# A change to a kernel

A Trainium2 kernel in raw Bass. Each change is traced through the code before it is run; then its result is given, and at the end why.

## The inputs

From the reference program:

~~~python
kernel_name = 'mk_prb_d2_jaxref_r8_f5b2c4'
~~~

The reference program's inputs, by name, type and shape:

~~~text
L0_attn_x: float32 [16, 256, 128]
L0_attn_Wq: float32 [128, 128]
L0_attn_Wk: float32 [128, 128]
L0_attn_Wv: float32 [128, 128]
L0_attn_Wo: float32 [128, 128]
L0_ffn_Wg: float32 [128, 8]
L0_ffn_bg: float32 [8]
L0_ffn_W1: float32 [8, 128, 512]
L0_ffn_b1: float32 [8, 512]
L0_ffn_W2: float32 [8, 512, 128]
L0_ffn_b2: float32 [8, 128]
L1_attn_w_qkv: float32 [128, 384]
L1_attn_w_proj: float32 [128, 128]
L1_attn_b_proj: float32 [128]
L1_ffn_W_r: float32 [128, 128]
L1_ffn_W_k: float32 [128, 128]
L1_ffn_W_v: float32 [128, 128]
L1_ffn_mu_r: float32 [128]
L1_ffn_mu_k: float32 [128]
~~~

## The kernel

This version passes the check below. Parts that the changes do not touch are left out, as marked.

~~~python
import functools
from contextlib import ExitStack
import numpy as np
import concourse.bass as bass
from concourse import mybir
P = 128
D = 128
H, DH = 16, 8
B, T = 16, 256
TOK = B * T
NT = TOK // P
GT = 4
NG = NT // GT
NE, HID, TOPK = 8, 512, 2
NC = HID // P
NS = TOK * TOPK // P + NE - 1
EPS_LN, EPS_DEN, EPS_GATE = 1e-5, 1e-6, 1e-8
BIG = 3.0e38
BIASP, NBIAS = NE * D, NE * D + D
CONSTS = {}
_at = 0
for _name, _n in (("ident", P), ("head_mask", P + H), ("cos", 2 * DH), ("sin", 2 * DH), ("first", NE),
# ... lines 23 to 26 left out
NCONST, NKEPT = _at, CONSTS["ones"][0]
def constant_table():
    c = np.zeros((P, NCONST), np.float32)
    row, col = np.arange(P)[:, None], np.arange(P)[None, :]
    def put(name, a):
        lo, hi = CONSTS[name]
        c[:, lo:hi] = a
    put("ident", row == col)
    put("tri_incl", row <= col)
    put("tri_excl", row < col)
# ... lines 37 to 52 left out
    put("tile_val", 2 * P * (n // (GT * TOPK) * GT + n % GT))
    return c
def build(nc, x_in, Wq, Wk, Wv, Wo, Wg, bg, W1, b1, W2, b2, w_qkv, w_proj, b_proj, W_r, W_k, W_v,
          mu_r, mu_k, consts, out):
    f32, f32r, bf16, i32 = mybir.dt.float32, mybir.dt.float32r, mybir.dt.bfloat16, mybir.dt.int32
    ALU, ACT, AX = mybir.AluOpType, mybir.ActivationFunctionType, mybir.AxisListType
    ds = bass.ds
    st = ExitStack()
    def sbuf(name, shape, dt=f32):
        return st.enter_context(nc.sbuf_tensor(name, shape, dt))
    def sem(name):
        return st.enter_context(nc.semaphore(name))
    xn_dram = nc.dram_tensor("xn_rows", (TOK, D), f32, kind="Internal").ap()
    y_dram = nc.dram_tensor("expert_rows", (TOK * TOPK + NS * P, D), f32, kind="Internal").ap()
    cst = sbuf("cst", [P, NKEPT])
    def const(name):
        lo, hi = CONSTS[name]
        return cst[:, lo:hi]
    def passing(name):
        lo, hi = CONSTS[name]
        return cq[:, lo - NKEPT:hi - NKEPT]
    ident = const("ident")
    x_sb = sbuf("x_sb", [P, NT, D])
    NB = 4
    xn = [sbuf(f"xn{p}", [P, GT, D]) for p in range(NB)]
    xT = [sbuf(f"xT{p}", [P, GT, P]) for p in range(2)]
    NQ = 3 * D + NE
    DA = D + H
    NW = 2 * D + DA
# ... lines 82 to 84 left out
    NX = 4
    w1 = [sbuf(f"w1_{n}", [P, HID]) for n in range(NX)]
    b1T = sbuf("b1T", [P, NE * NC])
    w2_sb = sbuf("w2_sb", [P, NE * NC, D])
    wT = sbuf("wT", [P, 4, P])
    w_in = sbuf("w_in", [P, NQ])
    wqkv2 = sbuf("wqkv2", [P, 3 * D])
# ... lines 92 to 137 left out
    AHEAD = 6
    xg = [sbuf(f"xg{n}", [P, D]) for n in range(NX)]
    ye = [sbuf(f"ye{n}", [P, D]) for n in range(NX)]
    xgT = [sbuf(f"xgT{n}", [P, P]) for n in range(2)]
    hidT = xT
    E9 = DH + 1
    HED = H * E9 * DH
# ... lines 145 to 147 left out
    def kept(r, p):
        return 2 if r else p
    w_raw = outer[0][:, 0:8 * P].rearrange("p (n c) -> p n c", c=P)
    tri_r = sbuf("tri_r", [P, P], f32r)
# ... lines 152 to 156 left out
    def routing(b, lo, n):
        return b[:, lo * NT * NE:(lo + n) * NT * NE]
    oh = routing(outer[1], 0, 2).rearrange("p (k a e) -> p k a e", k=TOPK, e=NE)
    lg, eqs = (routing(outer[1], n, 1).rearrange("p (a e) -> p a e", e=NE) for n in (2, 3))
# ... lines 161 to 166 left out
    hot_val = [outer[0].bitcast(bf16)[:, p * 2 * NSP * N8:(p + 1) * 2 * NSP * N8]
               .rearrange("p (m j s t) -> p m j s t", m=2, j=N8 // 2, t=2) for p in range(2)]
    sums = sbuf("sums", [P, H, E9])
    rden = sbuf("rden", [P, H])[:, :]
    def row(n):
        return r32[:, n, :]
    y_tok, yT0 = sbuf("y_tok", [P, D])[:, :], sbuf("yT0", [P, P])[:, :]
    ps_all = st.enter_context(nc.psum_tensor("banks", [P, 8 * 512], f32))
    ps = [ps_all[:, n * 512:(n + 1) * 512] for n in range(8)]
    consts_in, passing_in, wts_in, late_in = sem("consts_in"), sem("passing_in"), sem("wts_in"), sem("late_in")
    x_loaded = [sem(f"x_loaded{g}") for g in range(NG)]
    w_late_in, w_late_ps, w_late_ready = sem("w_late_in"), sem("w_late_ps"), sem("w_late_ready")
    wT_ps, wT_ready = sem("wT_ps"), sem("wT_ready")
    bias_in, bias_split, bias_rows = sem("bias_in"), sem("bias_split"), sem("bias_rows")
    small_ready, pool_const, warmed, bias_zero = sem("small_ready"), sem("pool_const"), sem("warmed"), sem("bias_zero")
    zeros_ready = sem("zeros_ready")
    ln_stats, ln_mv, ve_ready, rstd_part, shift_part, rstd_ready, xn_ready = (
        [sem(f"{name}{layer}") for layer in range(2)]
        for name in ("ln_stats", "ln_mv", "ve_ready", "rstd_part", "shift_part", "rstd_ready", "xn_ready"))
    xT_ps, xT_ready = sem("xT_ps"), sem("xT_ready")
    xn_saved = [sem(f"xn_saved{n}") for n in range(NB)]
    qkv_ps, v_raw = sem("qkv_ps"), sem("v_raw")
    route, gate_in, gate_exp, logits_read = sem("route"), sem("gate_in"), sem("gate_exp"), sem("logits_read")
    rank_in, rank_ps, starts_ready, places_ps = sem("rank_in"), sem("rank_ps"), sem("starts_ready"), sem("places_ps")
    turn_key, turn_keys, turn_ready, slots_ps = sem("turn_key"), sem("turn_keys"), sem("turn_ready"), sem("slots_ps")
    hot_ready, hot_by_tile, hot_by_row, tab_ps, exp_ps, exp_ready, idx_ready = (
        sem("hot_ready"), sem("hot_by_tile"), sem("hot_by_row"), sem("tab_ps"), sem("exp_ps"), sem("exp_ready"), sem("idx_ready"))
    rope_ready, rot_ready, rot_last, exp_part, phi_parts, phi_ready = (
        sem("rope_ready"), sem("rot_ready"), sem("rot_last"), sem("exp_part"), sem("phi_parts"), sem("phi_ready"))
    xg_in = [sem(f"xg_in{n}") for n in range(NX)]
    w1_in = [sem(f"w1_in{n}") for n in range(NX)]
    w2_in = sem("w2_in")
    xgT_ps, xgT_ready, up_ps, gelu_ready = sem("xgT_ps"), sem("xgT_ready"), sem("up_ps"), sem("gelu_ready")
    down_ps, ye_ready = sem("down_ps"), sem("ye_ready")
    ye_out = [sem(f"ye_out{n}") for n in range(NX)]
    ones_ready = sem("ones_ready")
    high_ready, low_ready = sem("high_ready"), sem("low_ready")
    outer_ready, cum_ps, cq_ready, sums_ready, y_ready = (
        sem("outer_ready"), sem("cum_ps"), sem("cq_ready"), sem("sums_ready"), sem("y_ready"))
    rden_ready, yT_ps, yT_ready, o_ps, x_attn = (
        sem("rden_ready"), sem("yT_ps"), sem("yT_ready"), sem("o_ps"), sem("x_attn"))
    ITS = NG // 2
    def from_(g, n):
        return not isinstance(g, int) or g >= n
    def till(g, n):
        return not isinstance(g, int) or g <= n
    def moments(v, layer, g, n):
        for k in range(GT):
            last = nc.vector.bn_stats(stats[n][:, k, :], x_sb[:, ds(g * GT + k, 1), :])
        last.then_inc(ln_stats[layer], 1)
        v.wait_ge(ln_stats[layer], g + 1)
        for k in range(GT):
            last = nc.vector.bn_aggr(mv[n][:, k, :], stats[n][:, k, :])
        last.then_inc(ln_mv[layer], 1)
    def deviation(pool, layer, g, n):
        pool.wait_ge(ln_mv[layer], g + 1)
        nc.gpsimd.tensor_tensor(ve[n][:, :], mv[n][:, :, 1], eps4[:, :], ALU.add).then_inc(ve_ready[layer], 1)
        pool.wait_ge(ve_ready[layer], g + 1)
        nc.gpsimd.tensor_tensor(rstd[n][:, :], ve[n][:, :], mhalf[:, :], ALU.pow).then_inc(rstd_part[layer], 1)
        pool.wait_ge(rstd_part[layer], g + 1)
        nc.gpsimd.tensor_tensor(minus[n][:, :], mv[n][:, :, 0], rstd[n][:, :], ALU.mult).then_inc(shift_part[layer], 1)
        pool.wait_ge(shift_part[layer], g + 1)
        nc.gpsimd.tensor_tensor(shift[n][:, :], zero4[:, :], minus[n][:, :], ALU.subtract).then_inc(rstd_ready[layer], 1)
    def normalise(act, layer, g, lo=0, hi=GT):
        n = g % NB
        act.wait_ge(rstd_ready[layer], g + 1)
        if g >= NB:
            if layer == 0:
                act.wait_ge(xT_ps, g - NB + 1)
                act.wait_ge(xn_saved[n], g // NB * 16)
            else:
                act.wait_ge(xT2_ps, g - NB + 1)
        for k in range(lo, hi):
            last = nc.scalar.activation(xn[n][:, k, :], x_sb[:, g * GT + k, :], ACT.Identity,
                                        scale=rstd[g][:, k:k + 1], bias=shift[g][:, k:k + 1])
        if hi == GT:
            last.then_inc(xn_ready[layer], 1)
    def keep_warm(n, bank=2):
        for _ in range(n):
            nc.tensor.matmul(ps[bank], zeros_bf[:, :], zeros_bf[:, :].unsqueeze(1).broadcast_to([P, 4, P]),
                             start=True, stop=True)
    def xT_tensor(pe, g, p):
        pe.wait_ge(xn_ready[0], g + 1)
        if from_(g, 2):
            pe.wait_ge(xT_ready, g - 1)
        for k in range(GT):
            last = nc.tensor.transpose(ps[p][:, k * P:(k + 1) * P], xn[g % NB][:, k, :], ident)
        last.then_inc(xT_ps, 1)
    NV = NQ - 2 * D
    def project1_tensor(pe, g, h, p):
        pe.wait_ge(xT_ready, g + 1)
        if g:
            pe.wait_ge(rope_ready, g * 2 + h - 1)
            pe.wait_ge(v_raw, g * 2 + h - 1)
        for t in range(2):
            k = 2 * h + t
            nc.tensor.matmul(ps[4 + h][:, t * 2 * D:(t + 1) * 2 * D], xT[p][:, k, :], w_in[:, 0:2 * D],
                             start=True, stop=True)
            last = nc.tensor.matmul(ps[6 + h][:, t * NV:(t + 1) * NV], xT[p][:, k, :], w_in[:, 2 * D:NQ],
                                    start=True, stop=True)
        last.then_inc(qkv_ps, 1)
    def xT_scalar(act, g, p):
        act.wait_ge(xT_ps, g + 1)
        if from_(g, 2):
            act.wait_ge(qkv_ps, (g - 1) * 2)
        nc.scalar.copy(xT[p][:, :, :].rearrange("p a b -> p (a b)"), ps[p]).then_inc(xT_ready, 1)
    def project1_scalar(act, g, h):
        act.wait_ge(qkv_ps, g * 2 + h + 1)
        nc.scalar.copy(qkv3[:, ds(g * GT + 2 * h, 2), 2 * D:NQ],
                       ps[6 + h][:, 0:2 * NV].rearrange("p (t c) -> p t c", t=2)).then_inc(v_raw, 1)
    def by_position(name):
        return const(name).rearrange("p (t d) -> p t d", d=DH).unsqueeze(2).broadcast_to([P, 2, 2 * H, DH])
    def rope_products(v, g, h):
        v.wait_ge(qkv_ps, g * 2 + h + 1)
        raw = ps[4 + h].rearrange("p (t h d) -> p t h d", t=2, d=DH)
        for name, a in (("cos", qkv3), ("sin", qk_exp)):
            last = nc.vector.tensor_tensor(a[:, ds(g * GT + 2 * h, 2), 0:2 * D].rearrange("p t (h d) -> p t h d", d=DH),
                                           raw, by_position(name), ALU.mult)
        last.then_inc(rope_ready, 1)
    def split_biases(pool):
        pool.wait_ge(bias_in, 16 * 5)
        nc.gpsimd.tensor_copy(bias_part[:, 0, :], bias_sp[:, :]).then_inc(bias_split, 1)
        pool.wait_ge(bias_split, 1)
        nc.gpsimd.tensor_tensor(bias_rest[:, 0, :], bias_sp[:, :], bias_part[:, 0, :], ALU.subtract).then_inc(bias_split, 1)
        pool.wait_ge(bias_split, 2)
        nc.gpsimd.tensor_copy(bias_part[:, 1, :], bias_rest[:, 0, :]).then_inc(bias_split, 1)
        pool.wait_ge(bias_split, 3)
        nc.gpsimd.tensor_tensor(bias_rest[:, 1, :], bias_rest[:, 0, :], bias_part[:, 1, :], ALU.subtract).then_inc(bias_split, 1)
        pool.wait_ge(bias_split, 4)
        nc.gpsimd.tensor_copy(bias_part[:, 2, :], bias_rest[:, 1, :]).then_inc(bias_split, 1)
    def rope_terms(g, f):
        half = DH // 2
        q = qkv3[:, ds(g * GT, GT), 0:2 * D].rearrange("p t (h d) -> p t h d", d=DH)
        e = qk_exp[:, ds(g * GT, GT), :].rearrange("p t (h d) -> p t h d", d=DH)
        return q[:, :, :, f * half:(f + 1) * half], e[:, :, :, (1 - f) * half:(2 - f) * half]
    def rope_sum(pool, g):
        pool.wait_ge(rope_ready, g * 2 + 2)
        for f in range(2):
            a, b = rope_terms(g, f)
            last = nc.gpsimd.tensor_tensor(a, a, b, ALU.add)
        last.then_inc(rot_ready, 1)
    BY_VECTOR = (NG - 2, NG - 1)
    def rope_sum_vector(v, g, f):
        v.wait_ge(rope_ready, g * 2 + 2)
        a, b = rope_terms(g, f)
        nc.vector.tensor_tensor(a, a, b, ALU.add).then_inc(rot_last, 1)
    def exp_relu(act, g):
        if g in BY_VECTOR:
            act.wait_ge(rot_last, 2 * BY_VECTOR.index(g) + 2)
        else:
            act.wait_ge(rot_ready, g + 1)
        nc.scalar.activation(qk_exp[:, ds(g * GT, GT), :], qkv3[:, ds(g * GT, GT), 0:2 * D], ACT.Exp).then_inc(exp_part, 1)
        if g < NG - 1:
            relu(act, g)
    def relu(act, g):
        act.wait_ge(exp_part, g + 1)
        q = qkv3[:, ds(g * GT, GT), 0:2 * D]
        nc.scalar.activation(q, q, ACT.Relu).then_inc(phi_parts, 1)
    CHUNKS = ((0, 24), (24, NT))
    NBLOCK = NT + NG
    BLOCKS = NBLOCK * NE
    by_group = ps[3][:, 0:BLOCKS].rearrange("p (g c) -> p g c", g=NG)
    tile_ranks, totals = by_group[:, :, 0:GT * NE], by_group[:, :, GT * NE:]
    def rank_tensor(pe, c):
# ... lines 331 to 333 left out
        if c == 0:
            pe.wait_ge(bias_zero, 1)
            nc.tensor.matmul(o, ones_bf[32:64, :], bias3[32:64, 0:BLOCKS], start=True, stop=False,
                             skip_group_check=True)
        for i in range(lo, hi):
            behind_it = i + i // GT + 1
            nc.tensor.matmul(o[:, behind_it * NE:], ones_bf[:, :],
                             m_bf[:, i, :].unsqueeze(1).broadcast_to([P, NBLOCK - behind_it, NE]),
                             start=False, stop=False, skip_group_check=True)
        nc.tensor.matmul(tile_ranks[:, lo // GT:hi // GT, :], tri_bf[:, :],
                         m_bf[:, lo:hi, :].rearrange("p (g i) e -> p g (i e)", i=GT),
                         start=False, stop=False, skip_group_check=True).then_inc(rank_ps, 1)
    def starts_tensor(pe):
        pe.wait_ge(starts_ready, 1)
        nc.tensor.matmul(ps[3][:, 0:BLOCKS], ones_bf[:, :], starts[:, :].unsqueeze(1).broadcast_to([P, NBLOCK, NE]),
                         start=False, stop=True, skip_group_check=True).then_inc(places_ps, 1)
    def turns_tensor(pe):
        pe.wait_ge(turn_key, 1)
        pe.wait_ge(v_raw, NG * 2)
        nc.tensor.matmul(ps[6][:, 0:NSP], ones_r[:, :].bitcast(f32), by_turn[:, 0, :], start=True, stop=True
                         ).then_inc(turn_keys, 1)
        keep_warm(6)
        pe.wait_ge(turn_ready, 1)
        pe.wait_ge(w_late_ready, 1)
        nc.tensor.matmul(ps[7][:, 0:NSP], row_mat[:, :], turn_hot[:, :], start=True, stop=True).then_inc(slots_ps, 1)
        nc.tensor.matmul(ps[1][0:1, 0:NSP], expert_bf[:, :], turn_hot[:, :], start=True, stop=True).then_inc(exp_ps, 1)
    READY_AT = (20, 25)
    SUMS_AT = tuple(1 + i * 33 // 16 + 2 * sum(i > n for n in READY_AT) for i in range(NT + 2))
    def gather(pool, j):
        n = j % NX
        if j >= NX:
            pool.wait_ge(xgT_ps, j - NX + 1)
        pool.indirect_dma_start(out=xg[n][:, :], out_offset=None, in_=xn_dram,
                                in_offset=bass.IndirectOffsetOnAxis(ap=slot_tok[:, j:j + 1], axis=0)
                                ).then_inc(xg_in[n], 16)
    def scatter(pool, j):
        n = j % NX
        pool.wait_ge(ye_ready, j + 1)
        pool.indirect_dma_start(out=y_dram, out_offset=bass.IndirectOffsetOnAxis(ap=slot_dst[:, j:j + 1], axis=0),
                                in_=ye[n][:, :], in_offset=None).then_inc(ye_out[n], 16)
    def slot(base, s):
        return base + s
    def load_w1(sp, base, s, e):
        j, n = slot(base, s), s % NX
        if from_(j, NX):
            sp.wait_ge(up_ps, j - NX + 1)
        sp.dma_start(w1[n][:, :], W1[ds(e, 1), :, :].rearrange("a f h -> f (a h)")).then_inc(w1_in[n], 16)
    def xg_transpose(pe, base, s):
        j, n = slot(base, s), s % NX
        pe.wait_ge(xg_in[n], (base // NX + s // NX + 1) * 16)
        if from_(j, 1):
            pe.wait_ge(xgT_ready, j)
        nc.tensor.transpose(ps[6][:, 0:P], xg[n][:, :], ident).then_inc(xgT_ps, 1)
    def up(pe, base, s):
        j, p, n = slot(base, s), s % 2, s % NX
        pe.wait_ge(w1_in[n], (base // NX + s // NX + 1) * 16)
        pe.wait_ge(xgT_ready, j + 1)
        if from_(j, 2):
            pe.wait_ge(gelu_ready, j - 1)
        for c in range(NC):
            last = nc.tensor.matmul(ps[3 + p][:, c * P:(c + 1) * P], w1[n][:, c * P:(c + 1) * P], xgT[p][:, :],
                                    start=True, stop=True)
        last.then_inc(up_ps, 1)
    def down(pe, base, s, e):
        j, p = slot(base, s), s % 2
        pe.wait_ge(gelu_ready, j + 1)
        if from_(j, 1):
            pe.wait_ge(ye_ready, j)
        y = ps[7][:, 0:D]
        nc.tensor.matmul(y, ones_bf[:, :], bias3[:, ds(e * D, D)], start=True, stop=False)
        for c in range(NC):
            last = nc.tensor.matmul(y, hidT[p][:, c, :], w2_sb[:, ds(e * NC + c, 1), :],
                                    start=False, stop=(c == NC - 1))
        last.then_inc(down_ps, 1)
    def xgT_copy(act, base, s):
        j, p = slot(base, s), s % 2
        act.wait_ge(xgT_ps, j + 1)
        if from_(j, 2):
            act.wait_ge(up_ps, j - 1)
        nc.scalar.copy(xgT[p][:, :], ps[6][:, 0:P]).then_inc(xgT_ready, 1)
    def gelu(act, base, s, e):
        j, p = slot(base, s), s % 2
        act.wait_ge(up_ps, j + 1)
        if from_(j, 2):
            act.wait_ge(down_ps, j - 1)
        for c in range(NC):
            last = nc.scalar.activation(hidT[p][:, c, :], ps[3 + p][:, c * P:(c + 1) * P], ACT.Gelu_apprx_tanh,
                                        bias=b1T[:, ds(e * NC + c, 1)])
        last.then_inc(gelu_ready, 1)
    def out_copy(act, base, s):
        j, n = slot(base, s), s % NX
        act.wait_ge(down_ps, j + 1)
        if from_(j, NX):
            act.wait_ge(ye_out[n], (base // NX + s // NX) * 16)
        nc.scalar.copy(ye[n][:, :], ps[7][:, 0:D]).then_inc(ye_ready, 1)
    def some(base, s):
        return not isinstance(base, int) or 0 <= base + s < NS
    def expert_tensor(pe, base, s, expert, between=None):
        if some(base, s + 2):
            xg_transpose(pe, base, s + 2)
        if some(base, s + 1):
            up(pe, base, s + 1)
        e = expert(base + s) if some(base, s) else None
        if between:
            between()
        if some(base, s):
            down(pe, base, s, e)
    def expert_scalar(act, base, s, expert, between=None):
        if some(base, s + 2):
            xgT_copy(act, base, s + 2)
        if some(base, s + 1):
            gelu(act, base, s + 1, expert(base + (s + 1)))
        if between:
            between()
        if some(base, s):
            out_copy(act, base, s)
    def phi(v, b, p):
        v.wait_ge(phi_parts, b // 2 + 1)
        nc.vector.scalar_tensor_tensor(out=phib[p][:, :, :], in0=qk_exp[:, ds(b * 2, 2), :], scalar=1.0,
                                       in1=qkv3[:, ds(b * 2, 2), 0:2 * D], op0=ALU.min, op1=ALU.add).then_inc(phi_ready, 1)
    def attn_outer(v, b, r, p):
        k = phib[p][:, r, D:2 * D].rearrange("p (h d) -> p h d", d=DH)
        vv = qkv3[:, ds(b * 2 + r, 1), 2 * D:NW].rearrange("p a (e h) -> p h (a e)", h=H)
        if from_(b, 1):
            v.wait_ge(high_ready, b * 2 - 1 + r)
            v.wait_ge(low_ready, b * 2 - 1 + r)
        if r == 0:
            v.wait_ge(phi_ready, b + 1)
        nc.vector.tensor_tensor(outer[r].rearrange("p (h e d) -> p h e d", e=E9, d=DH),
                                k.unsqueeze(2).broadcast_to([P, H, E9, DH]),
                                vv.unsqueeze(3).broadcast_to([P, H, E9, DH]), ALU.mult).then_inc(outer_ready, 1)
    def attn_high(act, b, r, p):
        i = b * 2 + r
        act.wait_ge(outer_ready, i + 1)
        if from_(b, 2 - r):
            act.wait_ge(cum_ps, b * 2 - (0 if r else 2))
        nc.scalar.copy(high[kept(r, p)], outer[r]).then_inc(high_ready, 1)
    def attn_low(v, b, r, p):
        v.wait_ge(high_ready, b * 2 + r + 1)
        n = kept(r, p)
        nc.vector.tensor_tensor(low[n], outer[r], high[n].bitcast(f32), ALU.subtract).then_inc(low_ready, 1)
    HEADS = ((0, 5), (5, 10), (10, H))
    def attn_cumsum(pe, b, r, p):
# ... lines 477 to 479 left out
        pe.wait_ge(low_ready, i + 1)
        parts = [(tri_r, kept(r, p))] + ([(ones_r, kept(0, p))] if r else [])
        for n, (lo, hi) in enumerate(HEADS):
            cols = slice(lo * E9 * DH, hi * E9 * DH)
            o = ps[n][:, 0:(hi - lo) * E9 * DH]
            for m, (w, at) in enumerate(parts):
                nc.tensor.matmul(o, w[:, :], high[at][:, cols], start=(m == 0), stop=False)
                last = nc.tensor.matmul(o, w[:, :], low[at][:, cols], start=False, stop=(m == len(parts) - 1))
        last.then_inc(cum_ps, 1)
    def attn_apply(v, b, r, p):
        i = b * 2 + r
        v.wait_ge(cum_ps, i + 1)
        q = phib[p][:, r, 0:D].rearrange("p (h d) -> p h d", d=DH)
        for n, (lo, hi) in enumerate(HEADS):
            last = nc.vector.tensor_tensor(
                cq4[:, lo:hi, :, :], ps[n][:, 0:(hi - lo) * E9 * DH].rearrange("p (h e d) -> p h e d", e=E9, d=DH),
                q[:, lo:hi, :].unsqueeze(2).broadcast_to([P, hi - lo, E9, DH]), ALU.mult)
        last.then_inc(cq_ready, 1)
    def attn_sums(v, i):
        v.wait_ge(cq_ready, i + 1)
        nc.vector.tensor_reduce(sums[:, :, :], cq4, AX.X, ALU.add).then_inc(sums_ready, 1)
    def attn_reciprocal(v, i):
        v.wait_ge(sums_ready, i + 1)
        nc.vector.reciprocal(rden, sums[:, :, DH]).then_inc(rden_ready, 1)
    def attn_divide(v, i):
        v.wait_ge(rden_ready, i + 1)
        if from_(i, 1):
            v.wait_ge(yT_ps, i)
        nc.vector.scalar_tensor_tensor(out=y_tok.rearrange("p (h e) -> p h e", e=DH),
                                       in0=rden.unsqueeze(2).broadcast_to([P, H, DH]), scalar=1.0 / EPS_DEN,
                                       in1=sums[:, :, 0:DH], op0=ALU.min, op1=ALU.mult).then_inc(y_ready, 1)
    def attn_transpose(pe, i):
        pe.wait_ge(y_ready, i + 1)
        if from_(i, 1):
            pe.wait_ge(x_attn, i)
        nc.tensor.transpose(ps[5][:, 0:P], y_tok, ident).then_inc(yT_ps, 1)
    def attn_yT(act, i):
        act.wait_ge(yT_ps, i + 1)
        if from_(i, 1):
            act.wait_ge(o_ps, i)
        nc.scalar.copy(yT0, ps[5][:, 0:P]).then_inc(yT_ready, 1)
    def attn_project(pe, i):
        pe.wait_ge(yT_ready, i + 1)
        nc.tensor.matmul(ps[5][:, 0:D], yT0, wT[:, 0, :], start=True, stop=False)
        nc.tensor.matmul(ps[5][:, 0:D], ident, x_sb[:, ds(i, 1), :], start=False, stop=True).then_inc(o_ps, 1)
    def attn_x(act, i):
        act.wait_ge(o_ps, i + 1)
        nc.scalar.copy(x_sb[:, ds(i, 1), :].rearrange("p a d -> p (a d)"), ps[5][:, 0:D]).then_inc(x_attn, 1)
    def steps(eng, expert_step, even, odd, first=None, second=None, last=None):
        for j in range(-2, SUMS_AT[-1] + 2):
            if first and j == SUMS_AT[0] - 2:
                first()
            between = None
            if j == SUMS_AT[0] - 2:
                between = second
            elif j in SUMS_AT:
                between = functools.partial(even, SUMS_AT.index(j))
            elif j - 1 in SUMS_AT:
                between = functools.partial(odd, SUMS_AT.index(j - 1))
            elif last and j == SUMS_AT[NT] - 1:
                between = last
            expert_step(eng, 0, j, between=between)
    at = [0]
    def view(n):
        at[0] += n
        return qkv[:, at[0] - n:at[0]]
    GP = GT * P
    y_moe = qk_exp[:, :, :].rearrange("p n (k c) -> p n k c", k=TOPK)
    xT2 = [view(2 * (T + 1)) for _ in range(2)]
    mix_t = [[view(GP) for _ in range(2)] for _ in range(2)]
    e_q, r_q, phi_q = view(GP), view(GP), view(GP)
    e_k, r_k, phi_k = view(GP), view(GP), view(GP)
    v_aug = view(GT * DA).rearrange("p (n c) -> p n c", c=DA)
    kvm = view(2 * DA).rearrange("p (b c) -> p b c", c=DA)
    rcp = view(GT * H).rearrange("p (n h) -> p n h", h=H)
    y1 = view(GP)
    yT1 = view(GP)
    tanh_r = view(GP)
    k_relu, k_act = view(GP), view(GP)
    res = [outer[p][:, 0:GP] for p in range(2)]
    assert at[0] <= NT * NW
    kv_bank = ps_all[:, 2 * 512:4 * 512].rearrange("p (n c) -> p n c", c=2 * D)
    nd_bank = ps_all[:, 6 * 512:8 * 512].rearrange("p (n c) -> p n c", c=256)
    y_in = [sem(f"y_in{g}") for g in range(NG)]
    x1_part, x1_tile = sem("x1_part"), sem("x1_tile")
    def slots_till(g):
        return min((g + 1) * GT * TOPK + NE - 1, NS)
    xT2_ps, xT2_ready, mu_x, mixed = sem("xT2_ps"), sem("xT2_ready"), sem("mu_x"), sem("mixed")
    q_ps, kv_ps, r_ps, kf_ps = sem("q_ps"), sem("kv_ps"), sem("r_ps"), sem("kf_ps")
# ... lines 569 to 577 left out
    def x1_of(g):
        return x_sb[:, ds(g * GT, GT), :].rearrange("p a c -> p (a c)")
    def load_y(sp, g):
        for n in range(NX):
            sp.wait_ge(ye_out[n], 16 * len(range(n, slots_till(g), NX)))
        sp.wait_ge(phi_ready, 2 * (g + 1))
        sp.dma_start(y_moe[:, g * GT:(g + 1) * GT, :, :].rearrange("p n k c -> p n (k c)"),
                     y_dram[0:TOK * TOPK, :].rearrange("(n p k) d -> p n (k d)", p=P, k=TOPK)[:, g * GT:(g + 1) * GT, :]
                     ).then_inc(y_in[g], 16)
    def combine(v, g, lo=0, hi=GT):
        def part(n, k):
            i = g * GT + n
            return nc.vector.scalar_tensor_tensor(out=x_sb[:, i, :], in0=y_moe[:, i, k, :], scalar=sel[k][:, i:i + 1],
                                                  in1=x_sb[:, i, :], op0=ALU.mult, op1=ALU.add)
        v.wait_ge(y_in[g], 16)
        v.wait_ge(x_attn, g * GT + hi)
# ... lines 594 to 599 left out
    def x1_moments(v, g):
        v.wait_ge(x1_tile, (g + 1) * GT)
        moments(v, 1, g, g)
    def xT2_transpose(pe, g):
        pe.wait_ge(xn_ready[1], g + 1)
        if from_(g, 1):
            pe.wait_ge(xT2_ready, g)
        else:
            pe.wait_ge(cq_ready, NT)
        if from_(g, 3):
            pe.wait_ge(yT1_ready, g - 2)
        for n in range(GT):
            last = nc.tensor.transpose(ps[1][:, n * P:(n + 1) * P], xn[g % NB][:, n, :], ident)
        last.then_inc(xT2_ps, 1)
    def xT2_of(p):
        return xT2[p].rearrange("p (b t) -> p b t", t=T + 1)
    def xT2_copy(act, g, p):
        act.wait_ge(xT2_ps, g + 1)
        if from_(g, 2):
            act.wait_ge(q_ps, g - 1)
            act.wait_ge(mixed, g - 1)
        nc.scalar.copy(xT2_of(p)[:, :, 1:T + 1], ps[1].rearrange("p (b t) -> p b t", t=T)).then_inc(xT2_ready, 1)
    def mu_scalar(act, g, p):
        act.wait_ge(xT2_ready, g + 1)
        if from_(g, 2):
            act.wait_ge(kf_ps, g - 1)
        for m in range(2):
            last = nc.scalar.activation(mix_t[p][m].rearrange("p (b t) -> p b t", t=T), xT2_of(p)[:, :, 1:T + 1],
                                        ACT.Copy, scale=mu[:, m:m + 1])
        last.then_inc(mu_x, 1)
    def mix(v, g, p):
        v.wait_ge(mu_x, g + 1)
        for m in range(2):
            t = mix_t[p][m].rearrange("p (b t) -> p b t", t=T)
            last = nc.vector.scalar_tensor_tensor(out=t, in0=xT2_of(p)[:, :, 0:T], scalar=one_mu[:, m:m + 1],
                                                  in1=t, op0=ALU.mult, op1=ALU.add)
        last.then_inc(mixed, 1)
    def phi_k_vector(v, g):
        v.wait_ge(kparts, g + 1)
        if from_(g, 1):
            v.wait_ge(KV_ps, g)
        nc.vector.scalar_tensor_tensor(out=phi_k, in0=e_k, scalar=1.0, in1=r_k, op0=ALU.min, op1=ALU.add
                                       ).then_inc(phik_ready, 1)
    def phi_q_vector(v, g):
        v.wait_ge(qparts, g + 1)
        if from_(g, 1):
            v.wait_ge(nd_ps, g)
        nc.vector.scalar_tensor_tensor(out=phi_q, in0=e_q, scalar=1.0, in1=r_q, op0=ALU.min, op1=ALU.add
                                       ).then_inc(phiq_ready, 1)
    def square_keys(v, g):
        v.wait_ge(relu_ready, g + 1)
        if from_(g, 1):
            v.wait_ge(vf_ps, g)
        nc.vector.tensor_tensor(k_act, k_relu, k_relu, ALU.mult).then_inc(kact_ready, 1)
    def mask_KV(v, g):
        v.wait_ge(KV_ps, g + 1)
        if from_(g, 1):
            v.wait_ge(nd_ps, g)
        nc.vector.tensor_tensor(kvm, ps[0].rearrange("p (b c) -> p b c", b=2)[:, :, 0:DA],
                                const("head_mask").unsqueeze(1).broadcast_to([P, 2, DA]), ALU.mult
                                ).then_inc(KV_ready, 1)
    def divide(v, g):
        v.wait_ge(nd_ps, g + 1)
        nc.vector.reciprocal(rcp, nd_bank[:, :, D:DA]).then_inc(rcp_ready, 1)
        v.wait_ge(rcp_ready, g + 1)
        if from_(g, 1):
            v.wait_ge(yT1_ps, g)
        nc.vector.tensor_tensor(y1.rearrange("p (n h d) -> p n h d", h=H, d=DH),
                                nd_bank[:, :, 0:D].rearrange("p n (h d) -> p n h d", d=DH),
                                rcp.unsqueeze(3).broadcast_to([P, GT, H, DH]), ALU.mult).then_inc(y1_ready, 1)
    def ffn(v, g, p):
        v.wait_ge(vf_ps, g + 1)
        v.wait_ge(tanh_ready, g + 1)
        if from_(g, 2):
            v.wait_ge(out_done[p], g // 2 * 16)
        nc.vector.scalar_tensor_tensor(out=res[p], in0=tanh_r, scalar=1.0, in1=ps[5], op0=ALU.add, op1=ALU.mult
                                       ).then_inc(ffn_ready, 1)
    def add_x1(pool, g, p):
        pool.wait_ge(ffn_ready, g + 1)
        nc.gpsimd.tensor_tensor(res[p], res[p], x1_of(g), ALU.add).then_inc(rest_ready, 1)
    def finish(v, g, p):
        v.wait_ge(rest_ready, g + 1)
        v.wait_ge(pr_ps, g + 1)
        nc.vector.tensor_tensor(res[p], ps[4], res[p], ALU.add).then_inc(res_ready, 1)
    def k_scalar(act, g):
        act.wait_ge(kv_ps, g + 1)
        if from_(g, 1):
            act.wait_ge(phik_ready, g)
            act.wait_ge(KV_ps, g)
        nc.scalar.activation(e_k.rearrange("p (n c) -> p n c", c=D), kv_bank[:, :, 0:D], ACT.Exp)
        nc.scalar.activation(r_k.rearrange("p (n c) -> p n c", c=D), kv_bank[:, :, 0:D], ACT.Relu).then_inc(kparts, 1)
        nc.scalar.copy(v_aug[:, :, 0:D], kv_bank[:, :, D:2 * D]).then_inc(v_ready, 1)
    def q_scalar(act, g):
        act.wait_ge(q_ps, g + 1)
        if from_(g, 1):
            act.wait_ge(phiq_ready, g)
        nc.scalar.activation(e_q, ps[7], ACT.Exp)
        nc.scalar.activation(r_q, ps[7], ACT.Relu).then_inc(qparts, 1)
    def yT1_copy(act, g):
        act.wait_ge(yT1_ps, g + 1)
        if from_(g, 1):
            act.wait_ge(pr_ps, g)
        nc.scalar.copy(yT1, ps[1]).then_inc(yT1_ready, 1)
    def keys_scalar(act, g):
        act.wait_ge(kf_ps, g + 1)
        if from_(g, 1):
            act.wait_ge(kact_ready, g)
        nc.scalar.activation(k_relu, ps[5], ACT.Relu).then_inc(relu_ready, 1)
    def gate_scalar(act, g):
        act.wait_ge(r_ps, g + 1)
        if from_(g, 1):
            act.wait_ge(ffn_ready, g)
        nc.scalar.activation(tanh_r, ps[4], ACT.Tanh, scale=0.5).then_inc(tanh_ready, 1)
    def kv_tensor(pe, g, p):
        pe.wait_ge(xT2_ready, g + 1)
        if from_(g, 1):
            pe.wait_ge(v_ready, g)
        else:
            pe.wait_ge(gelu_ready, NS)
            pe.wait_ge(cq_ready, NT)
        for n in range(GT):
            last = nc.tensor.matmul(kv_bank[:, n, :], xT2_of(p)[:, n // 2, 1 + (n % 2) * P:1 + (n % 2) * P + P],
                                    wqkv2[:, D:3 * D], start=True, stop=True)
        last.then_inc(kv_ps, 1)
    def q_tensor(pe, g, p):
        if from_(g, 1):
            pe.wait_ge(y1_ready, g)
        else:
            pe.wait_ge(ye_ready, NS)
            pe.wait_ge(xgT_ready, NS)
        nc.tensor.matmul(ps[7], wqkv2[:, 0:D], xT2_of(p)[:, :, 1:T + 1], start=True, stop=True).then_inc(q_ps, 1)
    def y1_transpose(pe, g):
        pe.wait_ge(y1_ready, g + 1)
        pe.wait_ge(xT2_ready, min(g + 3, NG) if isinstance(g, int) else g + 3)
        for n in range(GT):
            last = nc.tensor.transpose(ps[1][:, n * P:(n + 1) * P], y1[:, n * P:(n + 1) * P], ident)
        last.then_inc(yT1_ps, 1)
    def rk_tensor(pe, g, p):
# ... lines 738 to 742 left out
        for n in range(GT):
            last = nc.tensor.matmul(ps[4][:, n * P:(n + 1) * P], mix_t[p][0][:, n * P:(n + 1) * P], wT[:, 1, :],
                                    start=True, stop=True)
        last.then_inc(r_ps, 1)
        if from_(g, 1):
            pe.wait_ge(ffn_ready, g)
        else:
            pe.wait_ge(x_attn, NT)
        nc.tensor.matmul(ps[5], wT[:, 2, :], mix_t[p][1], start=True, stop=True).then_inc(kf_ps, 1)
    def project2_tensor(pe, g):
        pe.wait_ge(yT1_ready, g + 1)
        pe.wait_ge(tanh_ready, min(g + 2, NG) if isinstance(g, int) else g + 2)
        nc.tensor.matmul(ps[4], ones_bf[:, :], bias3[:, BIASP:BIASP + D].unsqueeze(1).broadcast_to([P, GT, D]),
                         start=True, stop=False, skip_group_check=True)
        for n in range(GT):
            last = nc.tensor.matmul(ps[4][:, n * P:(n + 1) * P], yT1[:, n * P:(n + 1) * P], wproj[:, :],
                                    start=False, stop=(n == GT - 1), skip_group_check=True)
        last.then_inc(pr_ps, 1)
    def KV_tensor(pe, g):
        pe.wait_ge(phik_ready, g + 1)
        pe.wait_ge(v_ready, g + 1)
        if from_(g, 1):
            pe.wait_ge(KV_ready, g)
        for b in range(2):
            for r in range(2):
                n = 2 * b + r
                last = nc.tensor.matmul(ps[0][:, b * 256:b * 256 + DA], phi_k[:, n * D:(n + 1) * D],
                                        v_aug[:, n, :], start=(r == 0), stop=(r == 1))
        last.then_inc(KV_ps, 1)
    def values_tensor(pe, g):
        pe.wait_ge(kact_ready, g + 1)
        for n in range(GT):
            last = nc.tensor.matmul(ps[5][:, n * P:(n + 1) * P], k_act[:, n * P:(n + 1) * P], wT[:, 3, :],
                                    start=True, stop=True)
        last.then_inc(vf_ps, 1)
    def nd_tensor(pe, g):
        pe.wait_ge(KV_ready, g + 1)
        pe.wait_ge(phiq_ready, g + 1)
        if from_(g, 1):
            pe.wait_ge(y1_ready, g)
        for n in range(GT):
            last = nc.tensor.matmul(nd_bank[:, n, 0:DA], phi_q[:, n * P:(n + 1) * P], kvm[:, n // 2, :],
                                    start=True, stop=True)
        last.then_inc(nd_ps, 1)
    AHEAD2 = 3
# ... lines 788 to 832 left out
    def group_pool(pool, g, p):
        add_x1(pool, g, p)
        if g + AHEAD2 < NG:
            deviation(pool, 1, g + AHEAD2, g + AHEAD2)
    def groups(eng, group):
        for g in range(NG):
            group(eng, g, g % 2)
    def expert_of(eng):
        reg = eng.alloc_register("expert")
        def expert(j):
            eng.reg_load(reg, slot_exp[0:1, ds(j, 1)])
            return eng.snap(reg, min_val=0, max_val=NE - 1)
        return expert
    with nc.Block() as block:
        @block.sync
        def _(sp):
            def load_x(g):
                tiles = slice(g * GT, (g + 1) * GT)
                sp.dma_start(x_sb[:, tiles, :],
                             x_in.rearrange("b t d -> (b t) d").rearrange("(n p) d -> p n d", p=P)[:, tiles, :]
                             ).then_inc(x_loaded[g], 16)
# ... lines 854 to 866 left out
            def save(g):
                n = g % NB
                sp.wait_ge(xn_ready[0], g + 1)
                sp.dma_start(xn_dram.rearrange("(n p) d -> p n d", p=P)[:, g * GT:(g + 1) * GT, :], xn[n][:, :, :]
                             ).then_inc(xn_saved[n], 16)
# ... lines 872 to 883 left out
            def load_w2(e):
                sp.wait_ge(tab_ps, e + 1)
                sp.dma_start(w2_sb[:, e * NC:(e + 1) * NC, :], W2[e, :, :].rearrange("(c p) f -> p c f", p=P)
                             ).then_inc(w2_in, 16)
            sp.wait_ge(exp_ready, 1)
            expert = expert_of(sp)
            for s in range(NX):
                load_w1(sp, 0, s, expert(s))
                load_w2(2 * s)
                load_w2(2 * s + 1)
            for j in range(NX, NS):
                load_w1(sp, j - j % NX, j % NX, expert(j))
                for g in range(NG - 1):
                    if j == slots_till(g) + 6:
                        load_y(sp, g)
            load_y(sp, NG - 1)
            def save_out(g, p):
                sp.wait_ge(res_ready, g + 1)
                sp.dma_start(out.rearrange("b t d -> (b t) d").rearrange("(n p) d -> p n d", p=P)[:, ds(g * GT, GT), :],
                             res[p].rearrange("p (n d) -> p n d", n=GT)).then_inc(out_done[p], 16)
            for g in range(NG):
# ... lines 905 to 908 left out
        def _(act):
# ... lines 910 to 914 left out
            act.wait_ge(wT_ps, 1)
            nc.scalar.copy(w_in[:, 0:2 * D], ps[4][:, 0:2 * P])
            nc.scalar.copy(w_in[:, 2 * D:3 * D].rearrange("p (e h) -> p h e", h=H),
                           ps[4][:, 2 * P:3 * P].rearrange("p (h e) -> p h e", e=DH)).then_inc(wT_ready, 1)
            normalise(act, 0, 0)
            xT_scalar(act, 0, 0)
            normalise(act, 0, 1)
            for g in range(NG):
# ... lines 923 to 927 left out
                if g == 0:
                    act.wait_ge(passing_in, 16)
                    nc.scalar.copy(ones_bf[:, :], passing("ones"))
                    nc.scalar.copy(tri_bf[:, :], passing("tri_excl"))
                    nc.scalar.copy(tri_r[:, :], passing("tri_incl"))
                    nc.scalar.copy(ones_r[:, :], passing("ones"))
                    nc.scalar.copy(tile_val[:, :, :].rearrange("p g n -> p (g n)"), passing("tile_val"))
                    nc.scalar.copy(row_mat[:, :], const("row_no").broadcast_to([P, P]))
                    nc.scalar.copy(row_no2[:, :, :], passing("iota").unsqueeze(2).broadcast_to([P, P, 2])
                                   ).then_inc(small_ready, 1)
                project1_scalar(act, g, 1)
                if g == NG - 2:
                    exp_relu(act, 0)
            act.wait_ge(w_late_ps, 1)
            nc.scalar.copy(wT[:, 0:3, :].rearrange("p a b -> p (a b)"), ps[0][:, 0:3 * P])
            nc.scalar.activation(wT[:, 3, :], ps[0][:, 3 * P:4 * P], ACT.Copy, scale=0.5)
            nc.scalar.copy(b1T[:, :], ps[1][:, 0:NE * NC]).then_inc(w_late_ready, 1)
            for g in range(1, NG - 1):
                exp_relu(act, g)
            for g in range(NG):
                p = g % 2
                act.wait_ge(hot_ready, g + 1)
                if g >= 2:
                    act.wait_ge(tab_ps, g - 1)
                for k in range(TOPK):
                    j = slice(k * GT // 2, (k + 1) * GT // 2)
                    last = nc.scalar.activation(hot_val[p][:, 1, j, :, :], hot_hi[p][:, j, :, :], ACT.Copy,
                                                scale=const("pair_no")[:, k:k + 1])
                last.then_inc(hot_by_row, 1)
            act.wait_ge(gate_in, 1)
            nc.scalar.activation(masked, behind, ACT.Exp)
            nc.scalar.activation(row(6), row(1), ACT.Exp).then_inc(gate_exp, 1)
            exp_relu(act, NG - 1)
            expert = expert_of(act)
            def even(i):
                if i >= 2:
                    attn_x(act, i - 2)
                if i == NT:
                    mu_scalar(act, 0, 0)
            def last():
                act.wait_ge(pads, 3)
                xT2_copy(act, 0, 0)
            def odd(i):
                if 1 <= i <= NT:
                    attn_yT(act, i - 1)
                if i + 2 < NT:
                    attn_high(act, i // 2 + 1, i % 2, 1 - i // 2 % 2)
                if NT - 6 <= i < NT - 2:
                    lo = i % 2 * 2
                    normalise(act, 1, (i - (NT - 6)) // 2, lo, lo + 2)
                if i == 3:
                    relu(act, NG - 1)
                if i == NT:
                    act.wait_ge(warmed, 1)
                    nc.scalar.activation(scrap["scalar"], scrap["zero"], ACT.Exp)
            def first():
                act.wait_ge(pool_const, 4)
                nc.scalar.activation(scrap["scalar"], scrap["zero"], ACT.Gelu_apprx_tanh).then_inc(warmed, 1)
                attn_high(act, 0, 0, 0)
            def second():
                attn_high(act, 0, 1, 0)
            steps(act, lambda act, base, s, between=None: expert_scalar(act, base, s, expert, between), even, odd,
                  first=first, second=second, last=last)
            groups(act, group_scalar)
            yT1_copy(act, NG - 1)
        @block.gpsimd
        def _(pool):
            for a, x in ((mhalf[:, :], -0.5), (eps4[:, :], EPS_LN), (zero4[:, :], 0.0), (scrap["zero"], 0.0)):
                nc.gpsimd.memset(a, x).then_inc(pool_const, 1)
            pool.wait_ge(pool_const, 4)
            for g in range(5):
                deviation(pool, 0, g, g)
            for g in range(NG):
                if g not in BY_VECTOR:
                    rope_sum(pool, g)
                if g + 5 < NG:
                    deviation(pool, 0, g + 5, g + 5)
                if g == 2:
                    split_biases(pool)
            pool.wait_ge(logits_read, len(CHUNKS))
            nc.gpsimd.memset(qkv3[:, :, 3 * D:NW], 1.0).then_inc(ones_ready, 1)
            pool.wait_ge(idx_ready, 1)
            for n in range(NB):
                pool.wait_ge(xn_saved[n], 16 * (NG // NB))
            for j in range(AHEAD):
                gather(pool, j)
            pool.wait_ge(idx_ready, 2)
            for j in range(NS):
                if j + AHEAD < NS:
# ... lines 1017 to 1024 left out
        def _(pe):
# ... lines 1026 to 1029 left out
            for n in range(3):
                last = nc.tensor.transpose(ps[4][:, n * P:(n + 1) * P], w_raw[:, n, :], ident)
            last.then_inc(wT_ps, 1)
            pe.wait_ge(wT_ready, 1)
# ... lines 1034 to 1043 left out
            for n in range(4):
                nc.tensor.transpose(ps[0][:, n * P:(n + 1) * P], w_raw[:, 3 + n, :], ident)
            nc.tensor.transpose(ps[1][:, 0:NE * NC], w_raw[0:NE * NC, 7, :], ident[0:NE * NC, 0:NE * NC]
                                ).then_inc(w_late_ps, 1)
            keep_warm(13)
# ... lines 1049 to 1055 left out
            for g in range(NG):
                pe.wait_ge(hot_by_tile, g + 1)
                pe.wait_ge(hot_by_row, g + 1)
                for n in range(N8):
                    last = nc.tensor.matmul(ps[2][:, 0:2 * NSP], hot_lo[g][:, n // 2, :, n % 2],
                                            hot_val[g % 2][:, :, n // 2, :, n % 2],
                                            start=(g == 0 and n == 0), stop=False, skip_group_check=True)
                last.then_inc(tab_ps, 1)
                keep_warm(2 if g + 1 < NG else 20, 0)
# ... lines 1065 to 1072 left out
            def even(i):
                if i >= 2:
                    attn_project(pe, i - 2)
                if i == NT:
                    kv_tensor(pe, 0, 0)
                if i < NT:
                    attn_cumsum(pe, i // 2, i % 2, i // 2 % 2)
            def odd(i):
                if 1 <= i <= NT:
                    attn_transpose(pe, i - 1)
                if i == NT:
                    xT2_transpose(pe, 1)
            def last():
                xT2_transpose(pe, 0)
# ... lines 1087 to 1091 left out
        def _(v):
            TT, TS, RED = nc.vector.tensor_tensor, nc.vector.tensor_scalar, nc.vector.tensor_reduce
# ... lines 1094 to 1096 left out
            def loaded_moments(g):
                v.wait_ge(x_loaded[g], 16)
                moments(v, 0, g, g)
            n_route = [0]
            def done(ins):
                n_route[0] += 1
                ins.then_inc(route, 1)
                v.wait_ge(route, n_route[0])
            def choose(c):
                lo, hi = CHUNKS[c]
                n = hi - lo
                def per_tile(a):
                    return a.unsqueeze(2).broadcast_to([P, n, NE])
                def per_expert(a):
                    return a.unsqueeze(1).broadcast_to([P, n, NE])
                v.wait_ge(v_raw, hi // 2)
                if c == 0:
# ... lines 1114 to 1161 left out
            done(nc.vector.scalar_tensor_tensor(out=turn[:, 3:4], in0=turn[:, 1:2], scalar=float(P), in1=turn[:, 2:3],
                                                op0=ALU.mult, op1=ALU.add))
            TS(by_turn[:, 0, :], ident[:, 0:NSP], turn[:, 3:4], None, ALU.mult).then_inc(turn_key, 1)
            flat = "p k (g i) e -> p k g (i e)"
            done(TT(prod.rearrange(flat, i=GT), tile_ranks.unsqueeze(1).broadcast_to([P, TOPK, NG, GT * NE]),
# ... lines 1167 to 1186 left out
            def hot(o, numbers, n, at):
                return TT(o, numbers[:, 0:n, :].unsqueeze(1).broadcast_to([P, N8 // 2, n, 2]), pairs(at, n), ALU.is_equal)
            def pairs(a, n):
                return a.rearrange("p (j t) -> p j t", t=2).unsqueeze(2).broadcast_to([P, N8 // 2, n, 2])
            def slots_hot(g):
                if g >= 2:
                    v.wait_ge(hot_by_tile, g - 1)
                    v.wait_ge(hot_by_row, g - 1)
                hot(hot_hi[g % 2], slot_no2, NSP, pos_hi[:, g, :]).then_inc(hot_ready, 1)
# ... lines 1196 to 1222 left out
            def gates():
                done(nc.vector.reciprocal(row(8), row(5)))
                done(TT(row(7), row(6), row(8), ALU.mult))
                done(nc.vector.scalar_tensor_tensor(out=row(9), in0=row(8), scalar=EPS_GATE, in1=row(7), op0=ALU.add, op1=ALU.add))
                done(nc.vector.reciprocal(row(3), row(9)))
                TT(sel[0][:, :], row(8), row(3), ALU.mult)
                done(TT(sel[1][:, :], row(7), row(3), ALU.mult))
            def tile(b, r, p):
                i = b * 2 + r
                attn_apply(v, b, r, p)
                if till(b, B - 2):
                    attn_outer(v, b + 1, r, 1 - p)
                attn_sums(v, i)
                attn_reciprocal(v, i)
                attn_divide(v, i)
                if till(b, B - 2):
                    attn_low(v, b + 1, r, 1 - p)
                if r == 1 and till(b, B - 3):
                    phi(v, b + 2, p)
# ... lines 1242 to 1265 left out
            finish(v, NG - 1, 1)
    return st
_INS = ['L0_attn_x', 'L0_attn_Wq', 'L0_attn_Wk', 'L0_attn_Wv', 'L0_attn_Wo', 'L0_ffn_Wg', 'L0_ffn_bg', 'L0_ffn_W1',
        'L0_ffn_b1', 'L0_ffn_W2', 'L0_ffn_b2', 'L1_attn_w_qkv', 'L1_attn_w_proj', 'L1_attn_b_proj', 'L1_ffn_W_r',
        'L1_ffn_W_k', 'L1_ffn_W_v', 'L1_ffn_mu_r', 'L1_ffn_mu_k']
def kernel(**inputs):
    import concourse.bacc as _bacc
    from concourse.bass_utils import run_bass_kernel_spmd as _run
    nc = _bacc.Bacc("TRN2", target_bir_lowering=False, num_devices=1)
    arrays, args = {}, []
    for name in _INS:
        a = np.ascontiguousarray(inputs[name])
        arrays[f"in_{name}"] = a
        args.append(nc.dram_tensor(f"in_{name}", a.shape, mybir.dt.from_np(a.dtype), kind="ExternalInput").ap())
    arrays["in_consts"] = constant_table()
    args.append(nc.dram_tensor("in_consts", (P, NCONST), mybir.dt.float32, kind="ExternalInput").ap())
    out = nc.dram_tensor("out_0", (B, T, D), mybir.dt.float32, kind="ExternalOutput").ap()
    build(nc, *args, out)
    r = _run(nc, [arrays], core_ids=[0])
    return r.results[0]["out_0"]
~~~

## The check

Each version is built for the chip and then run in the instruction-level simulator with its race detector on. The run must end, and the outputs must be finite and agree with the reference within bounds. A version can fail by a data race, a semaphore race, a deadlock, NaN or inf, wrong values, a read of memory that it has not written, or a refusal by the build. The simulator fills memory that was never written with NaN and refuses most reads of bytes that still belong to an earlier tile.

## Change 1, to the kernel above

~~~diff
--- before.py
+++ after.py
@@ -205,6 +205,7 @@
         sem("outer_ready"), sem("cum_ps"), sem("cq_ready"), sem("sums_ready"), sem("y_ready"))
     rden_ready, yT_ps, yT_ready, o_ps, x_attn = (
         sem("rden_ready"), sem("yT_ps"), sem("yT_ready"), sem("o_ps"), sem("x_attn"))
+    tokens_put = sem("tokens_put")
     ITS = NG // 2
     def from_(g, n):
         return not isinstance(g, int) or g >= n
@@ -373,17 +374,21 @@
                                 in_=ye[n][:, :], in_offset=None).then_inc(ye_out[n], 16)
     def slot(base, s):
         return base + s
+    def xgT_bank(p):
+        return ps[6][:, p * P:(p + 1) * P]
+    def y_bank(p):
+        return ps[7][:, p * D:(p + 1) * D]
     def load_w1(sp, base, s, e):
         j, n = slot(base, s), s % NX
         if from_(j, NX):
             sp.wait_ge(up_ps, j - NX + 1)
         sp.dma_start(w1[n][:, :], W1[ds(e, 1), :, :].rearrange("a f h -> f (a h)")).then_inc(w1_in[n], 16)
     def xg_transpose(pe, base, s):
-        j, n = slot(base, s), s % NX
+        j, p, n = slot(base, s), s % 2, s % NX
         pe.wait_ge(xg_in[n], (base // NX + s // NX + 1) * 16)
-        if from_(j, 1):
-            pe.wait_ge(xgT_ready, j)
-        nc.tensor.transpose(ps[6][:, 0:P], xg[n][:, :], ident).then_inc(xgT_ps, 1)
+        if from_(j, 2):
+            pe.wait_ge(xgT_ready, j - 1)
+        nc.tensor.transpose(xgT_bank(p), xg[n][:, :], ident).then_inc(xgT_ps, 1)
     def up(pe, base, s):
         j, p, n = slot(base, s), s % 2, s % NX
         pe.wait_ge(w1_in[n], (base // NX + s // NX + 1) * 16)
@@ -397,9 +402,9 @@
     def down(pe, base, s, e):
         j, p = slot(base, s), s % 2
         pe.wait_ge(gelu_ready, j + 1)
-        if from_(j, 1):
-            pe.wait_ge(ye_ready, j)
-        y = ps[7][:, 0:D]
+        if from_(j, 2):
+            pe.wait_ge(ye_ready, j - 1)
+        y = y_bank(p)
         nc.tensor.matmul(y, ones_bf[:, :], bias3[:, ds(e * D, D)], start=True, stop=False)
         for c in range(NC):
             last = nc.tensor.matmul(y, hidT[p][:, c, :], w2_sb[:, ds(e * NC + c, 1), :],
@@ -410,7 +415,7 @@
         act.wait_ge(xgT_ps, j + 1)
         if from_(j, 2):
             act.wait_ge(up_ps, j - 1)
-        nc.scalar.copy(xgT[p][:, :], ps[6][:, 0:P]).then_inc(xgT_ready, 1)
+        nc.scalar.copy(xgT[p][:, :], xgT_bank(p)).then_inc(xgT_ready, 1)
     def gelu(act, base, s, e):
         j, p = slot(base, s), s % 2
         act.wait_ge(up_ps, j + 1)
@@ -421,11 +426,11 @@
                                         bias=b1T[:, ds(e * NC + c, 1)])
         last.then_inc(gelu_ready, 1)
     def out_copy(act, base, s):
-        j, n = slot(base, s), s % NX
+        j, p, n = slot(base, s), s % 2, s % NX
         act.wait_ge(down_ps, j + 1)
         if from_(j, NX):
             act.wait_ge(ye_out[n], (base // NX + s // NX) * 16)
-        nc.scalar.copy(ye[n][:, :], ps[7][:, 0:D]).then_inc(ye_ready, 1)
+        nc.scalar.copy(ye[n][:, :], y_bank(p)).then_inc(ye_ready, 1)
     def some(base, s):
         return not isinstance(base, int) or 0 <= base + s < NS
     def expert_tensor(pe, base, s, expert, between=None):
@@ -518,10 +523,12 @@
         if from_(i, 1):
             act.wait_ge(o_ps, i)
         nc.scalar.copy(yT0, ps[5][:, 0:P]).then_inc(yT_ready, 1)
+    def attn_tokens(act, i):
+        act.wait_ge(yT_ready, i + 1)
+        nc.scalar.copy(ps[5][:, 0:D], x_sb[:, i, :]).then_inc(tokens_put, 1)
     def attn_project(pe, i):
-        pe.wait_ge(yT_ready, i + 1)
-        nc.tensor.matmul(ps[5][:, 0:D], yT0, wT[:, 0, :], start=True, stop=False)
-        nc.tensor.matmul(ps[5][:, 0:D], ident, x_sb[:, ds(i, 1), :], start=False, stop=True).then_inc(o_ps, 1)
+        pe.wait_ge(tokens_put, i + 1)
+        nc.tensor.matmul(ps[5][:, 0:D], yT0, wT[:, 0, :], start=False, stop=True, skip_group_check=True).then_inc(o_ps, 1)
     def attn_x(act, i):
         act.wait_ge(o_ps, i + 1)
         nc.scalar.copy(x_sb[:, ds(i, 1), :].rearrange("p a d -> p (a d)"), ps[5][:, 0:D]).then_inc(x_attn, 1)
@@ -972,6 +979,8 @@
                     attn_yT(act, i - 1)
                 if i + 2 < NT:
                     attn_high(act, i // 2 + 1, i % 2, 1 - i // 2 % 2)
+                if 1 <= i <= NT:
+                    attn_tokens(act, i - 1)
                 if NT - 6 <= i < NT - 2:
                     lo = i % 2 * 2
                     normalise(act, 1, (i - (NT - 6)) // 2, lo, lo + 2)
~~~

### Trace

1. The diff, hunk by hunk.
 - A new semaphore `tokens_put`.
 - New helpers `xgT_bank(p)` and `y_bank(p)`: columns p*128 to p*128+128 of `ps[6]` and of `ps[7]`.
 - `xg_transpose`: writes `xgT_bank(p)`, and its wait goes from `xgT_ready >= j` (j >= 1) to `xgT_ready >= j - 1` (j >= 2).
 - `down`: writes `y_bank(p)`, and its wait goes from `ye_ready >= j` to `ye_ready >= j - 1` (j >= 2).
 - `xgT_copy` reads `xgT_bank(p)`.
 - `out_copy` gains p and reads `y_bank(p)`.
 - New `attn_tokens` on ScalarE: copies `x_sb[:, i, :]` into `ps[5][:, 0:D]`. `attn_project` loses the identity matmul, waits on `tokens_put`, and runs one matmul with `start=False`.
 - `odd` on ScalarE calls `attn_tokens(act, i - 1)` for 1 <= i <= NT, after `attn_high`.

2. `tokens_put` counts. The single incrementer is `attn_tokens`, by 1 per tile. `odd(i)` with i = 1..32 gives tiles 0..31; `attn_project` runs in `even(i)` for i = 2..33, also tiles 0..31, waiting 1..32. The counts match, and one engine increments in order.

3. The helpers. NS = 4096*2/128 + 7 = 71 slots. p is 0 or 1, so columns are 0:128 or 128:256 fp32, bytes 0:512 or 512:1024 of a 2 KiB bank. In bounds, but both halves lie in one bank on the same 128 partitions.

4. `xg_transpose`, first trips. Can a transpose write bank 6 while ScalarE still reads the other half? `steps` starts at j = -2. TensorE at -2: `xg_transpose` of slot 0, no `xgT_ready` wait. At -1: `xg_transpose` of slot 1, where `from_(1, 2)` is false, so its only wait is `pe.wait_ge(xg_in[n], ...)` for `xg[1]`. Only after it comes `up(0)` with `pe.wait_ge(xgT_ready, j + 1)`. ScalarE's `xgT_copy` of slot 0 waits `xgT_ps >= 1`, which the transpose of slot 0 satisfies. So the copy of slot 0 reads bank 6, columns 0:128, and the transpose of slot 1 writes bank 6, columns 128:256, with no edge between them.

5. Middle trip, step s = 10. TensorE runs transpose 12, `up(11)`, `between`, `down(10)`; then in step 11 transpose 13.
 - Waits before transpose 13: its own `xgT_ready >= 12`, meaning copies 0..11; `up(11)` also needed 12.
 - `down(10)` waits `gelu_ready >= 11`, and gelu 10 was issued by ScalarE in step 9, before `xgT_copy` of slot 12 in step 10. `ye_ready >= 9` is older still.
 - The `between` blocks wait on ScalarE results: `attn_project` needs `tokens_put` from an earlier step's `odd`, and `attn_transpose` needs `y_ready`. These may happen to delay some steps, but steps such as the one in item 4 carry no such block (`SUMS_AT` begins at 1).

 So transpose 13 and the copy of slot 12 are unordered by the expert waits. `up(12)`, which waits `xgT_ready >= 13`, comes after transpose 13. Last trip: transpose 70 waits `xgT_ready >= 69`, and the copy of slot 69 is open likewise.

6. Does disjointness of columns close this? The Trainium skill's PSUM page says a TensorE write and a ScalarE read of one bank and one 32-partition quadrant collide even at disjoint columns, with the hardware raising an error and readers getting wrong data; guarding must be by bank and quadrant. Both accesses cover all four quadrants. The old `xgT_ready >= j` gave exactly that guard. The suspicion holds.

7. `down`. Does bank 7 have the same exposure? `down(j)` waits `ye_ready >= j - 1`, i.e. copies 0..j-2. `down(1)` has no `ye_ready` wait and follows `gelu_ready >= 2`; ScalarE in step 0 issues gelu 1, then `out_copy` of slot 0, which waits `down_ps >= 1`. Gelu 1 precedes that copy, so nothing on TensorE waits for the copy before `down(1)` writes columns 128:256 of bank 7. Its `start=True` clears the written bits of the bank, though slot 0's group has ended, so values are untouched. The bank overlap is the same as in bank 6.

8. Same-half reuse. Transpose j and copy j-2: `xgT_ready >= j - 1` covers copy j-2. `down` j and `out_copy` j-2 likewise. Bytes are not overwritten early.

9. `attn_tokens` write against `attn_yT` read of `ps[5]`: `act.wait_ge(yT_ready, i + 1)` orders them. `attn_project` then reads `yT0` under `tokens_put`, which follows that wait. `attn_x` waits `o_ps`, and the next transpose waits `x_attn`. Bank 5 remains serial.

10. Will the matmul with `start=False` add or overwrite? The preceding access by TensorE to `ps[5][:, 0:P]` is the fp32 transpose of `y_tok`, over all 128 partitions and the same 128 columns. The PSUM page says ScalarE writes leave the bits alone and an fp32 transpose sets them. So the matmul adds onto the tokens, giving x + y Wo as the removed identity matmul did. Each tile has its own transpose first, so the bits are set for tiles 0, 16 and 31 alike. ScalarE writes fp32, which PSUM accepts.

11. Can `attn_tokens` sitting after `attn_high` cause a cycle? In `odd(i)`, `attn_high` of tile i+2 needs `outer_ready >= i + 3` and `cum_ps` up to i+1. TensorE issues cumsum i in `even(i)`, one step earlier, and the project of tile i-1 comes in `even(i + 1)`. `attn_outer` of i+2 in `tile` precedes `attn_sums(i)` and does not need project i-1. No cycle appears in the printed lines. `x_sb` tile i is read by `attn_tokens` before `attn_x` writes it through `o_ps`. The `attn_cumsum`, `group_*` and combine lines left out are not needed for this.

12. Weighing. The token seeding, counts and reuse of halves hold. The unordered pair, a TensorE write in bank 6 against a ScalarE read of the same bank, is met first at slots 1 and 0, then bank 7 at the `down` stage. No data value changes by bytes, so the forecast is a bank conflict reported as a race. The remaining doubt is whether conflict is judged by bank or only by bytes.

Verdict before the run: it fails with a data race (chance of passing: 17 in 100).

### Result

The version failed with a data race.

~~~text
PsumBankConflict: PSUM bank conflict (core 0): PE WRITE(banks) and the earlier Activation READ(banks) both use PSUM bank 6, partitions 0-31, and nothing orders them: the earlier instruction is Activation instruction #108 and engine PE is only synchronized with Activation instructions through #104.
Prior Instruction I-1004 : ACT TensorCopy wait:S[xgT_ps]>=1 out=[dt.float32@xgT0_set:[[128, 128], [1, 128]]] in=[dt.float32@banks_set+3072:[[4096, 128], [1, 128]]]  update:S[xgT_ready]++1
Current Instruction I-5495 :  PE Matmult wait:S[xg_in1]>=16 out=[dt.float32@banks_set+3200:[[4096, 128], [1, 128]]] in=[dt.float32@cst_set:[[451, 128], [1, 128]], dt.float32@xg1_set:[[128, 128], [1, 128]]] start_tensor_calc=True stop_tensor_calc=True is_transpose=True tile_size=(128, 128) tile_position=(0, 0)  update:S[xgT_ps]++1
~~~

## Why change 1 failed

Another version passed the same check. Against the failing version:

~~~diff
--- before.py
+++ after.py
@@ -374,21 +374,17 @@
                                 in_=ye[n][:, :], in_offset=None).then_inc(ye_out[n], 16)
     def slot(base, s):
         return base + s
-    def xgT_bank(p):
-        return ps[6][:, p * P:(p + 1) * P]
-    def y_bank(p):
-        return ps[7][:, p * D:(p + 1) * D]
     def load_w1(sp, base, s, e):
         j, n = slot(base, s), s % NX
         if from_(j, NX):
             sp.wait_ge(up_ps, j - NX + 1)
         sp.dma_start(w1[n][:, :], W1[ds(e, 1), :, :].rearrange("a f h -> f (a h)")).then_inc(w1_in[n], 16)
     def xg_transpose(pe, base, s):
-        j, p, n = slot(base, s), s % 2, s % NX
+        j, n = slot(base, s), s % NX
         pe.wait_ge(xg_in[n], (base // NX + s // NX + 1) * 16)
-        if from_(j, 2):
-            pe.wait_ge(xgT_ready, j - 1)
-        nc.tensor.transpose(xgT_bank(p), xg[n][:, :], ident).then_inc(xgT_ps, 1)
+        if from_(j, 1):
+            pe.wait_ge(xgT_ready, j)
+        nc.tensor.transpose(ps[6][:, 0:P], xg[n][:, :], ident).then_inc(xgT_ps, 1)
     def up(pe, base, s):
         j, p, n = slot(base, s), s % 2, s % NX
         pe.wait_ge(w1_in[n], (base // NX + s // NX + 1) * 16)
@@ -402,9 +398,9 @@
     def down(pe, base, s, e):
         j, p = slot(base, s), s % 2
         pe.wait_ge(gelu_ready, j + 1)
-        if from_(j, 2):
-            pe.wait_ge(ye_ready, j - 1)
-        y = y_bank(p)
+        if from_(j, 1):
+            pe.wait_ge(ye_ready, j)
+        y = ps[7][:, 0:D]
         nc.tensor.matmul(y, ones_bf[:, :], bias3[:, ds(e * D, D)], start=True, stop=False)
         for c in range(NC):
             last = nc.tensor.matmul(y, hidT[p][:, c, :], w2_sb[:, ds(e * NC + c, 1), :],
@@ -415,7 +411,7 @@
         act.wait_ge(xgT_ps, j + 1)
         if from_(j, 2):
             act.wait_ge(up_ps, j - 1)
-        nc.scalar.copy(xgT[p][:, :], xgT_bank(p)).then_inc(xgT_ready, 1)
+        nc.scalar.copy(xgT[p][:, :], ps[6][:, 0:P]).then_inc(xgT_ready, 1)
     def gelu(act, base, s, e):
         j, p = slot(base, s), s % 2
         act.wait_ge(up_ps, j + 1)
@@ -426,11 +422,11 @@
                                         bias=b1T[:, ds(e * NC + c, 1)])
         last.then_inc(gelu_ready, 1)
     def out_copy(act, base, s):
-        j, p, n = slot(base, s), s % 2, s % NX
+        j, n = slot(base, s), s % NX
         act.wait_ge(down_ps, j + 1)
         if from_(j, NX):
             act.wait_ge(ye_out[n], (base // NX + s // NX) * 16)
-        nc.scalar.copy(ye[n][:, :], y_bank(p)).then_inc(ye_ready, 1)
+        nc.scalar.copy(ye[n][:, :], ps[7][:, 0:D]).then_inc(ye_ready, 1)
     def some(base, s):
         return not isinstance(base, int) or 0 <= base + s < NS
     def expert_tensor(pe, base, s, expert, between=None):
~~~

The message names the pair: the PE transpose of slot 1, writing `banks_set+3200`, and the earlier Activation copy of slot 0, reading `banks_set+3072`. A bank is 512 fp32 columns, so 3072 = 6*512 is bank 6, column 0, and 3200 is column 128 of the same bank. The two halves of `xgT_bank(p)` share no bytes but share the bank.

The old guard `pe.wait_ge(xgT_ready, j)` for j >= 1 made each transpose follow the previous slot's copy. The change made it `if from_(j, 2): pe.wait_ge(xgT_ready, j - 1)`, so slot 1 waits only on `xg_in1` >= 16, as the message prints. The copy waits `xgT_ps` >= 1, met by slot 0's transpose, so nothing orders the two.

The repair restores `if from_(j, 1): pe.wait_ge(xgT_ready, j)` with the single region `ps[6][:, 0:P]`; the wait is the cure, and the same holds for `ye_ready` in `down`. The `attn_tokens` part stays and passes.

A run on a chip could be harmed if the two accesses overlap in time: the PSUM page of the Trainium skill reports that a TensorE write overlapping a ScalarE read of one bank and quadrant, even at disjoint columns, raises an error and mostly gives the reader wrong data. The rule comes from that page and the message.

The trace in hindsight. The forecast was right. Steps 4 and 6 decided it: slot 1's transpose has only the `xg_in` wait, and disjoint columns of one bank still conflict. The message shows the same instructions and the same single wait. One detail of step 5 is false: it lists `y_ready` among ScalarE results, but `attn_divide` on VectorE increments it; the finding there does not rest on it. The result settles the doubt left in step 12, whether the check judges by bank or by bytes: by bank. Step 7's second exposure, bank 7 in `down`, is absent from the passing version, which restores `ye_ready` >= j; whether it would be reported alone is not run. Steps 9 to 11, on `tokens_put` and the `start=False` matmul, are supported by the passing version, which keeps those lines; step 11 argued around left-out parts of `attn_cumsum` and the group functions.

To carry over. When a PSUM buffer is doubled and its wait loosened by one turn, check that the two halves lie in different banks (or quadrants), since disjoint columns of one bank still need the writer ordered behind the other engine's read.
